# A change to a kernel

A Trainium2 kernel in raw Bass for eight cores. Each change is traced through the code before it is run; then its result is given, and at the end why.

## The inputs

From the reference program:

~~~python
kernel_name = 'mk_conv_seq_d2_conv_nchw512_66f062'
~~~

The reference program's inputs, by name, type and shape, before any split over the cores:

~~~text
x: float32 [8, 512, 32, 32]
L0_conv_gn_w: float32 [512]
L0_conv_gn_b: float32 [512]
L0_conv_qkv_w: float32 [1536, 512]
L0_conv_qkv_b: float32 [1536]
L0_conv_proj_w: float32 [512, 512]
L0_conv_proj_b: float32 [512]
L1_conv_w_qkv: float32 [512, 1536]
L1_conv_b_qkv: float32 [1536]
L1_conv_w_proj: float32 [512, 512]
L1_conv_b_proj: float32 [512]
~~~

## The kernel

This version passes the check below.

~~~python
from contextlib import ExitStack
import concourse.bass as bass
from concourse import mybir
F32 = mybir.dt.float32
F32R = mybir.dt.float32r
ALU = mybir.AluOpType
ACT = mybir.ActivationFunctionType
AX_X = mybir.AxisListType.X
P = 128
LAYERS = 2
HEADS = 8
PAIRS = HEADS // 2
BANK = 512
GROUPS = 32
EPS = 1e-6
HI, LO = 0, 1
QUAD = 32
K_ORDER = (0, 2, 1, 3)
STEPS = 8 * PAIRS
SLOTS = 3
QUARTERS = 4 * PAIRS
BY_PE = 1
SHUFFLED = QUARTERS - BY_PE
def schedule(layer):
    items = [[] for _ in range(STEPS)]
    for p in range(PAIRS):
        for quarter in range(4):
            step = 8 * p + 2 * quarter + 5
            for part in range(2):
                if step + 2 + part < STEPS - 1:
                    items[step + 2 + part].append(("proj", p, quarter, part))
    for step, item in ((0, ("v", 0, 1)), (1, ("v", 0, 2)), (1, ("v", 0, 3)), (2, ("k", 1, 0)),
                       (3, ("k", 1, 1)), (3, ("q", 1, 0)), (4, ("q", 1, 1)), (5, ("v", 1, 0)), (6, ("v", 1, 1)), (8, ("v", 1, 2)),
                       (10, ("k", 2, 0)), (12, ("k", 2, 1)), (14, ("q", 2, 0)), (16, ("v", 1, 3)), (18, ("q", 2, 1)),
                       (20, ("k", 3, 0)), (22, ("k", 3, 1)), (22, ("q", 3, 0)), (24, ("q", 3, 1))):
        items[step].append(item)
    for p in range(PAIRS):
        for quarter in range(4):
            step = 8 * p + 2 * quarter + 5
            if step < STEPS - 1:
                items[step].append(("pv", p, quarter))
    return items
FIRST_K, FIRST_Q, SECOND_K = ("k", 0, 0), ("q", 0, 0), ("k", 0, 1)
BETWEEN = [("q", 0, 1), ("v", 0, 0)]
END_A = [("pv", 3, 1), ("turn", 60), ("proj", 3, 0, 0), ("turn", 61), ("proj", 3, 0, 1), ("turn", 62), ("turn", 63),
         ("proj", 3, 1, 0), ("proj", 3, 1, 1)]
END_B = [("pv", 3, 3), ("pv", 3, 2)]
END_C = [("proj", 3, 3, 0), ("proj", 3, 3, 1), ("proj", 3, 2, 0), ("proj", 3, 2, 1)]
WEIGHTS = [("k", 1, 0), ("q", 1, 1), ("v", 2, 3), ("v", 3, 4), ("o", 0, 5), ("k", 2, 6), ("q", 2, 8), ("o", 1, 11),
           ("k", 3, 13), ("o", 2, 18), ("q", 3, 19), ("v", 4, 20), ("v", 5, 21), ("k", 4, 24), ("q", 4, 25), ("o", 3, 27)]
def group_banks():
    order = [(0, ("norm", "mean")), (0, ("norm", "var")), (0, FIRST_K), (0, FIRST_Q), (0, SECOND_K)]
    for layer in range(LAYERS):
        order += [(layer, key) for key in BETWEEN]
        order += [(layer, key) for step in schedule(layer) for key in step]
        order += [(layer, key) for key in END_A + END_B + END_C]
        if layer + 1 < LAYERS:
            order += [(layer + 1, FIRST_K), (layer + 1, FIRST_Q), (layer + 1, SECOND_K)]
    return {key: n % 2 for n, key in enumerate(found for found in order if found[1][0] != "turn")}
def build(nc, x, w, b, gn, pb, y):
    C, T = x.shape
    KC = C // P
    D = C // HEADS
    SCALE = float(D) ** -0.5
    HALF = T // 2
    NC8 = T // P
    NB = T // QUAD
    assert D == 64 and KC == 4 and PAIRS == 4 and HALF == BANK and NC8 == 8
    with ExitStack() as ctx:
        def sb(name, shape, dt=F32):
            return ctx.enter_context(nc.sbuf_tensor(name, shape, dt))
        def sem(name):
            return ctx.enter_context(nc.semaphore(name))
        xs = sb("xs", [P, 2, KC, T], F32R)
        acc = sb("acc", [P, KC, T])
        wt = {n: sb(f"w_{n}", [P, 2, KC, P], F32R) for n in "qk"}
        wv = sb("w_v", [P, 2, KC, 2 * P], F32R)
        wo = [sb(f"w_o{i}", [P, 2, KC, P], F32R) for i in range(2)]
        stage = [sb(f"w_stage{i}", [P, KC, P]) for i in range(2)]
        qs = sb("q_heads", [P, 2, T])
        ks = sb("k_heads", [P, 2, T])
        vst = sb("v_pixels", [P, PAIRS, NC8, P])
        probs = [sb(f"probs{i}", [P, T]) for i in range(3)]
        blocks = [sb(f"probs_blocks{i}", [P, NB, 2, 2, QUAD]) for i in range(2)]
        pt = [sb(f"probs_t{i}", [P, NC8, 4, 2, 2 * QUAD]) for i in range(2)]
        o_sum = sb("o_sum", [P, 2, 256])
        o_hi = sb("o_hi", [P, 2, 256], F32R)
        ident = sb("ident", [P, P])
        o_lo = sb("o_lo", [P, 2, 256], F32R)
        averager = sb("averager", [P, P])
        bias = sb("bias", [P, LAYERS * PAIRS, 3])
        gnw = sb("gnw", [P, KC])
        gnb = sb("gnb", [P, KC])
        oscale = sb("oscale", [P, LAYERS])
        obias = sb("obias", [P, LAYERS, KC])
        stats = sb("stats", [P, KC, 2, 6])
        moments = sb("moments", [P, KC, 2])
        gmean = sb("gmean", [P, KC])
        cvar = sb("cvar", [P, KC])
        rstd = sb("rstd", [P, KC])
        power = sb("power", [P, KC])
        coef_a = sb("coef_a", [P, KC])
        coef_b = sb("coef_b", [P, KC])
        neg_max = sb("neg_max", [P, 2])
        row_sum = sb("row_sum", [P, 2])
        row_inv = sb("row_inv", [P, 8])
        ps_s = [ctx.enter_context(nc.psum_tensor(f"ps_scores{i}", [P, T], F32)) for i in range(SLOTS)]
        ps_m = [ctx.enter_context(nc.psum_tensor(f"ps_small{i}", [P, BANK], F32)) for i in range(2)]
        scores_ready = sem("scores_ready")
        max_ready = sem("max_ready")
        exp_done = sem("exp_done")
        inv_ready = sem("inv_ready")
        probs_ready = sem("probs_ready")
        blocks_ready = sem("blocks_ready")
        landed = [sem(f"landed{i}") for i in range(2)]
        pt_used = sem("pt_used")
        turned_out = [sem(f"turned_out_{name}") for name in ("act", "dve")]
        small_free = [sem(f"small_free{i}") for i in range(2)]
        to_act = sem("to_act")
        to_dve = sem("to_dve")
        o_out = sem("o_out")
        o_split = sem("o_split")
        act_own = sem("act_own")
        w_first = [sem(f"w_first{n}") for n in range(4)]
        stage_ready = [sem(f"stage_ready{i}") for i in range(2)]
        stage_used = [sem(f"stage_used{i}") for i in range(2)]
        w_hi = sem("w_hi")
        w_ready = {n: sem(f"w_ready_{n}") for n in "qkvo"}
        acc_ready = [sem(f"acc_ready{c}") for c in range(KC)]
        acc_done = sem("acc_done")
        out_ready = sem("out_ready")
        stored = sem("stored")
        dve_own = sem("dve_own")
        moments_ready = sem("moments_ready")
        var_ready = sem("var_ready")
        rstd_ready = sem("rstd_ready")
        coef_ready = sem("coef_ready")
        x_ready = [sem(f"x_ready{n}") for n in range(2)]
        x_hi = sem("x_hi")
        x_split = [[sem(f"x_split{half}_{n}") for n in range(2)] for half in range(2)]
        params = sem("params")
        const_ready = sem("const_ready")
        pool_own = sem("pool_own")
        bank = group_banks()
        steps = [schedule(layer) for layer in range(LAYERS)]
        KINDS = "qkvo"
        halves = [slice(0, HALF), slice(HALF, T)]
        OUTPUT = [halves[0], slice(3 * 256, T), slice(HALF, 3 * 256)]
        FIRST_W = [("k", 0), ("q", 0), ("v", 0), ("v", 1)]
        raw = blocks[0][:].rearrange("p j h b i -> p (j h b i)").rearrange("p (c t) -> p c t", c=KC)
        def hi_count(layer, half, c):
            return (2 * layer + half) * KC + c + 1
        def late(c):
            return c // (KC // 2)
        def first_w(n):
            return pt[0][:].rearrange("p c a h i -> p (c a h i)")[:, n * BANK:(n + 1) * BANK].rearrange("p (k m) -> p k m", k=KC)
        def w_tile(kind, pair, part):
            if kind == "v":
                return wv[:, part, :, pair % 2 * P:(pair % 2 + 1) * P]
            return wo[pair % 2][:, part] if kind == "o" else wt[kind][:, part]
        def passes(layer):
            used = [found for found in WEIGHTS if found[1] < PAIRS or layer + 1 < LAYERS]
            return [(len(WEIGHTS) * layer + n, *found) for n, found in enumerate(used)]
        every_pass = [(n, kind, layer * PAIRS + pair) for layer in range(LAYERS) for n, kind, pair, _ in passes(layer)]
        def load_stage(queue, n):
            found = [(kind, g) for m, kind, g in every_pass if m == n]
            for kind, g in found:
                queue.dma_start(stage[n % 2][:].rearrange("p k m -> p (k m)"), w[g, :, KINDS.index(kind), :]).then_inc(stage_ready[n % 2], 16)
        def landings(g):
            return 16 * 16 * len([n for n in range(g + 1) if n % QUARTERS < SHUFFLED and n % 2 == g % 2])
        def probs_of(u):
            return ks[:, 0, :] if u == 2 * STEPS - 1 else probs[u % 3][:]
        def turned_slot(layer, u):
            return ps_s[(2 * layer * STEPS + u + 1) % SLOTS]
        def turned_from(layer, u, half):
            return turned_slot(layer, u)[:, halves[half]].rearrange("p (c a i) -> p c a i", c=4, a=4)
        def turned_place(u, half):
            b, h = u // 2 % 2, u % 2
            return pt[u // 4 % 2][:, 4 * half:4 * half + 4, :, h, b * QUAD:(b + 1) * QUAD]
        def quarter_cols(quarter):
            return slice(quarter * 256, (quarter + 1) * 256)
        block = ctx.enter_context(nc.Block())
        @block.sync
        def _(sp):
            for c in range(KC):
                for half in range(2):
                    sp.dma_start(acc[:, c, halves[half]], x[c * P:(c + 1) * P, halves[half]]).then_inc(acc_ready[c], 16)
            for n, (kind, pair) in enumerate(FIRST_W):
                sp.dma_start(first_w(n).rearrange("p k m -> p (k m)"), w[pair, :, KINDS.index(kind), :]).then_inc(w_first[n], 16)
            sp.dma_start(bias[:], b.rearrange("t p j -> p t j")).then_inc(params, 16)
            sp.dma_start(gnw[:], gn[0]).then_inc(params, 16)
            sp.dma_start(gnb[:], gn[1]).then_inc(params, 16)
            sp.dma_start(obias[:], pb.rearrange("l p c -> p l c")).then_inc(params, 16)
            for n in range(2):
                load_stage(sp, n)
            def shuffle(g):
                sp.wait_ge(blocks_ready, 1).then_inc(blocks_ready, -1)
                if g > 1:
                    sp.wait_ge(pt_used, max(g - 1, g // QUARTERS * QUARTERS))
                for a in range(4):
                    for to in range(4):
                        sp.dma_start(pt[g % 2][to * QUAD:(to + 1) * QUAD, :, a, :, :].rearrange("p c h i -> p c (h i)"),
                                     blocks[g % 2][a * QUAD:(a + 1) * QUAD, to:NB:4, :, :, :].rearrange("p j h b i -> p j (h b i)")).then_inc(landed[g % 2], 16)
            for layer in range(LAYERS):
                for n in range(SHUFFLED):
                    shuffle(layer * QUARTERS + n)
            for pixels in OUTPUT:
                for c in range(KC):
                    sp.wait_ge(out_ready, 1).then_inc(out_ready, -1)
                    sp.dma_start(y[c * P:(c + 1) * P, pixels], acc[:, c, pixels]).then_inc(stored, 16)
            sp.wait_ge(stored, len(OUTPUT) * KC * 16)
        @block.tensor
        def _(pe):
            holder = {}
            def start_small(layer, key):
                n = bank[layer, key]
                pe.wait_ge(small_free[n], 1).then_inc(small_free[n], -1)
                holder[n] = (layer, key)
                return ps_m[n]
            def emptied(layer, key):
                if holder[bank[layer, key]] == (layer, key):
                    pe.wait_ge(small_free[bank[layer, key]], 1)
            def project_qk(layer, key):
                kind, pair, half = key
                fresh = kind == "k" and pair == 0
                if half == 0:
                    pe.wait_ge(w_ready[kind], 1).then_inc(w_ready[kind], -1)
                out = start_small(layer, key)
                if fresh:
                    terms = [(wl, HI, k) for k in range(KC) for wl in (HI, LO)] + [(HI, LO, k) for k in K_ORDER]
                else:
                    terms = [(wl, xl, k) for k in K_ORDER for wl, xl in ((HI, HI), (HI, LO), (LO, HI))]
                for n, (wl, xl, k) in enumerate(terms):
                    if fresh and xl == LO:
                        pe.wait_ge(x_split[half][late(k)], 1).then_inc(x_split[half][late(k)], -1)
                    elif fresh and wl == HI:
                        pe.wait_ge(x_hi, hi_count(layer, half, k))
                    last = nc.tensor.matmul(out[:], wt[kind][:, wl, k, :], xs[:, xl, k, halves[half]], start=n == 0, stop=n == len(terms) - 1)
                last.then_inc(to_act, 1)
            def project_v(layer, key):
                _, two, n = key
                if n == 0:
                    pe.wait_ge(w_ready["v"], 2).then_inc(w_ready["v"], -2)
                out = start_small(layer, key)
                terms = [(wl, xl, k) for k in K_ORDER for wl, xl in ((HI, HI), (LO, HI), (HI, LO))]
                for i in range(2):
                    pixels = slice((2 * n + i) * P, (2 * n + i + 1) * P)
                    for m, (wl, xl, k) in enumerate(terms):
                        last = nc.tensor.matmul(out[:, i * 256:(i + 1) * 256], xs[:, xl, k, pixels], wv[:, wl, k, :], start=m == 0, stop=m == len(terms) - 1)
                last.then_inc(to_act, 1)
            def scores(layer, step):
                p, qb = divmod(step, NC8)
                if qb == 0:
                    for key in (("k", p, 0), ("k", p, 1), ("q", p, 0)):
                        emptied(layer, key)
                if qb == NC8 // 2:
                    emptied(layer, ("q", p, 1))
                first = 2 * (layer * STEPS + step)
                if first + 1 >= SLOTS:
                    pe.wait_ge(exp_done, first + 2 - SLOTS)
                for half in range(2):
                    for h in range(2):
                        rows = slice(h * D, (h + 1) * D)
                        last = nc.tensor.matmul(ps_s[(first + h) % SLOTS][:, halves[half]], qs[rows, p % 2, qb * P:(qb + 1) * P], ks[rows, p % 2, halves[half]],
                                                start=True, stop=True)
                        if half == 1:
                            last.then_inc(scores_ready, 1)
            def turn_unit(layer, u):
                n = 2 * layer * STEPS + u
                pe.wait_ge(probs_ready, n + 1)
                if u % 4 < 3:
                    pe.wait_ge(exp_done, n + 2)
                else:
                    for done in turned_out:
                        pe.wait_ge(done, 4 * layer + 1)
                for half in range(2):
                    for c in range(4 * half, 4 * half + 4):
                        last = nc.tensor.transpose(turned_slot(layer, u)[:, c * P:(c + 1) * P], probs_of(u)[:, c * P:(c + 1) * P], ident[:])
                    last.then_inc(to_dve if half else to_act, 1)
            def attend(layer, key):
                _, p, quarter = key
                n = 4 * p + quarter
                if n < SHUFFLED:
                    pe.wait_ge(landed[quarter % 2], landings(QUARTERS * layer + n))
                else:
                    for done in turned_out:
                        pe.wait_ge(done, 4 * (layer + 1))
                out = start_small(layer, key)
                for c in range(NC8):
                    for h in range(2):
                        last = nc.tensor.matmul(out[h * D:(h + 1) * D, 0:256], vst[:, p, c, h * D:(h + 1) * D], pt[quarter % 2][:, c, :, h, :].rearrange("p a (b i) -> p b a i", b=2),
                                                start=c == 0, stop=c == NC8 - 1)
                last.then_inc(to_act, 1)
            def project_out(layer, key):
                _, p, quarter, part = key
                if quarter == 0 and part == 0:
                    pe.wait_ge(w_ready["o"], 1).then_inc(w_ready["o"], -1)
                if part == 0:
                    pe.wait_ge(o_split, 1).then_inc(o_split, -1)
                out = start_small(layer, key)
                for i in range(2):
                    for n, (wl, o) in enumerate(((HI, o_hi), (HI, o_lo), (LO, o_hi))):
                        last = nc.tensor.matmul(out[:, i * 256:(i + 1) * 256], wo[p % 2][:, wl, 2 * part + i, :], o[:, quarter % 2, :], start=n == 0, stop=n == 2)
                last.then_inc(to_dve, 1)
            def group_mean(key):
                pe.wait_ge(moments_ready, 1).then_inc(moments_ready, -1)
                out = start_small(0, key)
                nc.tensor.matmul(out[:, 0:2 * KC], averager[:], moments[:].rearrange("p c s -> p (c s)"), start=True, stop=True).then_inc(to_dve, 1)
            def group_var(key):
                pe.wait_ge(moments_ready, 1).then_inc(moments_ready, -1)
                out = start_small(0, key)
                nc.tensor.matmul(out[:, 0:KC], averager[:], cvar[:], start=True, stop=True).then_inc(to_dve, 1)
            def run(layer, key):
                if key[0] in "qk":
                    project_qk(layer, key)
                elif key[0] == "v":
                    project_v(layer, key)
                elif key[0] == "turn":
                    turn_unit(layer, key[1])
                elif key[0] == "pv":
                    attend(layer, key)
                else:
                    project_out(layer, key)
            pe.wait_ge(const_ready, 1)
            group_mean(("norm", "mean"))
            group_var(("norm", "var"))
            for key in (FIRST_K, FIRST_Q, SECOND_K):
                run(0, key)
            for layer in range(LAYERS):
                scores(layer, 0)
                for key in BETWEEN:
                    run(layer, key)
                for step in range(STEPS):
                    if step + 1 < STEPS:
                        scores(layer, step + 1)
                    for key in steps[layer][step]:
                        run(layer, key)
                for key in END_A + END_B + END_C:
                    run(layer, key)
                if layer + 1 < LAYERS:
                    for key in (FIRST_K, FIRST_Q, SECOND_K):
                        run(layer + 1, key)
        @block.scalar
        def _(act):
            def bias_at(layer, pair, j):
                return bias[:, layer * PAIRS + pair, j:j + 1]
            def own(instruction):
                instruction.then_inc(act_own, 1)
                act.wait_ge(act_own, 1).then_inc(act_own, -1)
            def exps(layer, u):
                n = 2 * layer * STEPS + u
                act.wait_ge(max_ready, 1).then_inc(max_ready, -1)
                nc.scalar.activation(probs_of(u), ps_s[n % SLOTS][:], ACT.Exp, bias=neg_max[:, u % 2:u % 2 + 1],
                                     accum_out=row_sum[:, u % 2:u % 2 + 1]).then_inc(exp_done, 1)
            def keep_qk(layer, key):
                kind, pair, half = key
                n = bank[layer, key]
                act.wait_ge(to_act, 1).then_inc(to_act, -1)
                nc.scalar.activation((qs if kind == "q" else ks)[:, pair % 2, halves[half]], ps_m[n][:], ACT.Identity, bias=bias_at(layer, pair, "qk".index(kind)),
                                     scale=SCALE if kind == "q" else 1.0).then_inc(small_free[n], 1)
            def keep_v(layer, key):
                _, two, i = key
                n = bank[layer, key]
                act.wait_ge(to_act, 1).then_inc(to_act, -1)
                nc.scalar.activation(vst[:, 2 * two:2 * two + 2, 2 * i:2 * i + 2, :].rearrange("p r c m -> p c r m"),
                                     ps_m[n][:].rearrange("p (c r m) -> p c r m", c=2, r=2), ACT.Copy).then_inc(small_free[n], 1)
            def keep_o(layer, key):
                _, p, quarter = key
                n = bank[layer, key]
                act.wait_ge(to_act, 1).then_inc(to_act, -1)
                act.sem_inc(pt_used, 1)
                nc.scalar.activation(o_hi[:, quarter % 2, :], ps_m[n][:, 0:256], ACT.Identity, bias=bias_at(layer, p, 2))
                own(nc.scalar.activation(o_sum[:, quarter % 2, :], ps_m[n][:, 0:256], ACT.Identity, bias=bias_at(layer, p, 2)))
                act.sem_inc(small_free[n], 1)
                act.sem_inc(o_out, 1)
            def keep_turned(layer, u):
                act.wait_ge(to_act, 1).then_inc(to_act, -1)
                nc.scalar.activation(turned_place(u, 0), turned_from(layer, u, 0), ACT.Copy).then_inc(turned_out[0], 1)
            def take(layer, key):
                if key[0] in "qk":
                    keep_qk(layer, key)
                elif key[0] == "v":
                    keep_v(layer, key)
                elif key[0] == "pv":
                    keep_o(layer, key)
                elif key[0] == "turn":
                    keep_turned(layer, key[1])
            def finish(layer, pixels, c):
                act.wait_ge(acc_done, 1).then_inc(acc_done, -1)
                nc.scalar.activation(acc[:, c, pixels], acc[:, c, pixels], ACT.Identity, bias=obias[:, layer, c:c + 1],
                                     scale=oscale[:, layer:layer + 1]).then_inc(out_ready if layer + 1 == LAYERS else x_ready[late(c)], 1)
            def normalise(half, c):
                nc.scalar.activation(raw[:, c, halves[half]], acc[:, c, halves[half]], ACT.Identity, bias=coef_b[:, c:c + 1], scale=coef_a[:, c:c + 1]).then_inc(x_ready[late(c)], 1)
            def round_w(kind, pair, source):
                nc.scalar.activation(w_tile(kind, pair, HI), source, ACT.Copy).then_inc(w_hi, 1)
            def next_stage(n):
                act.wait_ge(stage_used[n % 2], 1).then_inc(stage_used[n % 2], -1)
                load_stage(act, n + 2)
            for n, (kind, pair) in enumerate(FIRST_W):
                act.wait_ge(w_first[n], 16)
                round_w(kind, pair, first_w(n))
            act.wait_ge(coef_ready, 1)
            for half in range(2):
                for c in range(KC):
                    normalise(half, c)
            for key in (FIRST_K, FIRST_Q, SECOND_K):
                take(0, key)
            for layer in range(LAYERS):
                before = BETWEEN
                for step in range(STEPS):
                    inputs = [key for key in before if key[0] in "qkv"]
                    exps(layer, 2 * step)
                    for key in inputs[:1]:
                        take(layer, key)
                    exps(layer, 2 * step + 1)
                    for key in inputs[1:] + [key for key in before if key[0] == "pv"]:
                        take(layer, key)
                    for n, kind, pair, at in passes(layer):
                        if at + 1 == step:
                            next_stage(n)
                    for n, kind, pair, at in passes(layer):
                        if at == step:
                            act.wait_ge(stage_ready[n % 2], 16).then_inc(stage_ready[n % 2], -16)
                            round_w(kind, pair, stage[n % 2][:])
                    before = steps[layer][step]
                for key in before + END_A:
                    take(layer, key)
                for c in range(KC):
                    finish(layer, halves[0], c)
                for key in END_B:
                    take(layer, key)
                for pixels in (halves[1:] if layer + 1 < LAYERS else OUTPUT[1:]):
                    for c in range(KC):
                        finish(layer, pixels, c)
                if layer + 1 < LAYERS:
                    for key in (FIRST_K, FIRST_Q, SECOND_K):
                        take(layer + 1, key)
        @block.vector
        def _(dve):
            def own(instruction):
                instruction.then_inc(dve_own, 1)
                dve.wait_ge(dve_own, 1).then_inc(dve_own, -1)
            def maxima(layer, u):
                dve.wait_ge(scores_ready, 1).then_inc(scores_ready, -1)
                nc.vector.tensor_reduce(neg_max[:, u % 2:u % 2 + 1], ps_s[(2 * layer * STEPS + u) % SLOTS][:], AX_X, ALU.max, negate=True).then_inc(max_ready, 1)
            def inverse(layer, u):
                dve.wait_ge(exp_done, 2 * layer * STEPS + u + 1)
                nc.vector.reciprocal(row_inv[:, u % 8:u % 8 + 1], row_sum[:, u % 2:u % 2 + 1]).then_inc(inv_ready, 1)
            def turn(layer, u):
                if u >= 4 * SHUFFLED:
                    return
                g = layer * QUARTERS + u // 4
                if u % 4 == 0 and g > 1:
                    dve.wait_ge(landed[g % 2], landings(g - 2))
                dve.wait_ge(probs_ready, 2 * layer * STEPS + u + 1)
                done = nc.vector.transpose(blocks[g % 2][:, :, u % 2, u // 2 % 2, :], probs_of(u).rearrange("p (j i) -> p j i", i=QUAD))
                if u % 4 == 3:
                    done.then_inc(blocks_ready, 1)
            def add_projection(layer, key):
                _, p, quarter, part = key
                n = bank[layer, key]
                dve.wait_ge(to_dve, 1).then_inc(to_dve, -1)
                at = acc[:, 2 * part:2 * part + 2, quarter_cols(quarter)]
                add = nc.vector.tensor_tensor(at, ps_m[n][:].rearrange("p (c q) -> p c q", c=2), at, ALU.add)
                if p == PAIRS - 1 and quarter in ((1, 2, 3) if layer + 1 == LAYERS else (1, 2)):
                    own(add)
                    dve.sem_inc(small_free[n], 1)
                    dve.sem_inc(acc_done, 2)
                else:
                    add.then_inc(small_free[n], 1)
            def keep_turned(layer, u):
                dve.wait_ge(to_dve, 1).then_inc(to_dve, -1)
                nc.vector.tensor_copy(turned_place(u, 1), turned_from(layer, u, 1)).then_inc(turned_out[1], 1)
            def take(layer, key):
                if key[0] == "proj":
                    add_projection(layer, key)
                elif key[0] == "turn":
                    keep_turned(layer, key[1])
            def channel_stats(n):
                c, half = n // 2, n % 2
                nc.vector.bn_stats(stats[:, c, half, :], acc[:, c, half * HALF:(half + 1) * HALF]).then_inc(dve_own, 1)
            def channel_moments():
                dve.wait_ge(dve_own, 2 * KC).then_inc(dve_own, -2 * KC)
                for c in range(KC):
                    last = nc.vector.bn_aggr(moments[:, c, :], stats[:, c])
                last.then_inc(moments_ready, 1)
            def last_step():
                dve.wait_ge(dve_own, 1).then_inc(dve_own, -1)
            def group_mean():
                dve.wait_ge(to_dve, 1).then_inc(to_dve, -1)
                n = bank[0, ("norm", "mean")]
                own(nc.vector.tensor_copy(gmean[:], ps_m[n][:, 0:2 * KC].rearrange("p (c s) -> p c s", s=2)[:, :, 0]))
                dve.sem_inc(small_free[n], 1)
            def deviation():
                nc.vector.tensor_tensor(cvar[:], moments[:, :, 0], gmean[:], ALU.subtract).then_inc(dve_own, 1)
            def deviation_squared():
                last_step()
                nc.vector.tensor_tensor(cvar[:], cvar[:], cvar[:], ALU.mult).then_inc(dve_own, 1)
            def channel_variance():
                last_step()
                nc.vector.tensor_tensor(cvar[:], cvar[:], moments[:, :, 1], ALU.add).then_inc(moments_ready, 1)
            def group_variance():
                dve.wait_ge(to_dve, 1).then_inc(to_dve, -1)
                n = bank[0, ("norm", "var")]
                own(nc.vector.tensor_scalar(rstd[:], ps_m[n][:, 0:KC], EPS, None, ALU.add))
                dve.sem_inc(small_free[n], 1)
                dve.sem_inc(var_ready, 1)
            def coefficients():
                dve.wait_ge(rstd_ready, 1)
                nc.vector.tensor_tensor(coef_a[:], rstd[:], gnw[:], ALU.mult).then_inc(dve_own, 1)
                last_step()
                nc.vector.tensor_tensor(coef_b[:], gmean[:], coef_a[:], ALU.mult).then_inc(dve_own, 1)
                last_step()
                nc.vector.tensor_tensor(coef_b[:], gnb[:], coef_b[:], ALU.subtract).then_inc(coef_ready, 1)
            def split_first(half, c):
                nc.vector.tensor_scalar(xs[:, HI, c, halves[half]], acc[:, c, halves[half]], coef_a[:, c:c + 1], coef_b[:, c:c + 1],
                                        ALU.mult, ALU.add).then_inc(x_hi, 1)
            def split_hi(half, c):
                dve.wait_ge(x_ready[late(c)], 1).then_inc(x_ready[late(c)], -1)
                nc.vector.tensor_copy(xs[:, HI, c, halves[half]], acc[:, c, halves[half]]).then_inc(x_hi, 1)
            def rest_x(layer, half, c, source):
                dve.wait_ge(x_hi, hi_count(layer, half, c))
                nc.vector.tensor_tensor(xs[:, LO, c, halves[half]], source[:, c, halves[half]], xs[:, HI, c, halves[half]].bitcast(F32), ALU.subtract).then_inc(x_split[half][1], 1)
            nc.vector.memset(oscale[:, 0:1], 2.0 ** -0.5)
            own(nc.vector.memset(oscale[:, 1:2], 1.0))
            for n in range(2):
                dve.sem_inc(small_free[n], 1)
            for c in range(KC):
                dve.wait_ge(acc_ready[c], 32)
                channel_stats(2 * c)
                channel_stats(2 * c + 1)
            channel_moments()
            group_mean()
            deviation()
            deviation_squared()
            channel_variance()
            group_variance()
            dve.wait_ge(params, 64)
            coefficients()
            own(nc.vector.tensor_scalar(bias[:, :, 0], bias[:, :, 0], SCALE, None, ALU.mult))
            own(nc.vector.tensor_scalar(obias[:, 0, :], obias[:, 0, :], oscale[:, 0:1], None, ALU.mult))
            for half in range(2):
                for c in range(KC):
                    split_first(half, c)
                for c in range(KC // 2, KC):
                    dve.wait_ge(x_ready[1], 1).then_inc(x_ready[1], -1)
                    rest_x(0, half, c, raw)
            for layer in range(LAYERS):
                before = []
                for step in range(STEPS):
                    projections = [key for key in before if key[0] == "proj"]
                    maxima(layer, 2 * step)
                    if step:
                        inverse(layer, 2 * step - 1)
                        turn(layer, 2 * step - 2)
                    for key in projections:
                        add_projection(layer, key)
                    maxima(layer, 2 * step + 1)
                    inverse(layer, 2 * step)
                    if step:
                        turn(layer, 2 * step - 1)
                    before = steps[layer][step]
                inverse(layer, 2 * STEPS - 1)
                for key in before + END_A:
                    take(layer, key)
                if layer + 1 < LAYERS:
                    for c in range(KC):
                        split_hi(0, c)
                    for c in range(KC // 2, KC):
                        rest_x(layer + 1, 0, c, acc)
                for key in END_C:
                    take(layer, key)
                if layer + 1 < LAYERS:
                    for c in range(KC):
                        split_hi(1, c)
                    for c in range(KC // 2, KC):
                        rest_x(layer + 1, 1, c, acc)
        @block.gpsimd
        def _(pool):
            def own(instruction):
                instruction.then_inc(pool_own, 1)
                pool.wait_ge(pool_own, 1).then_inc(pool_own, -1)
            def scale_probs(layer, u):
                pool.wait_ge(inv_ready, 1).then_inc(inv_ready, -1)
                nc.gpsimd.tensor_tensor(probs_of(u), probs_of(u), row_inv[:, u % 8:u % 8 + 1].to_broadcast([P, T]), ALU.mult).then_inc(probs_ready, 1)
            def rest_x(layer, half, c, source):
                pool.wait_ge(x_hi, hi_count(layer, half, c))
                nc.gpsimd.tensor_tensor(xs[:, LO, c, halves[half]], source[:, c, halves[half]], xs[:, HI, c, halves[half]].bitcast(F32), ALU.subtract).then_inc(x_split[half][0], 1)
            def rest_w(kind, pair, source):
                pool.wait_ge(w_hi, 1).then_inc(w_hi, -1)
                own(nc.gpsimd.tensor_tensor(w_tile(kind, pair, LO), source, w_tile(kind, pair, HI).bitcast(F32), ALU.subtract))
                pool.sem_inc(w_ready[kind], 1)
            def rest_o(quarter):
                pool.wait_ge(o_out, 1).then_inc(o_out, -1)
                nc.gpsimd.tensor_tensor(o_lo[:, quarter % 2, :], o_sum[:, quarter % 2, :], o_hi[:, quarter % 2, :].bitcast(F32), ALU.subtract).then_inc(o_split, 1)
            def inverse_root():
                pool.wait_ge(var_ready, 1).then_inc(var_ready, -1)
                nc.gpsimd.tensor_tensor(rstd[:], rstd[:], power[:], ALU.pow).then_inc(rstd_ready, 1)
            per_group = C // GROUPS
            own(nc.gpsimd.memset(ident[:], 0.0))
            nc.gpsimd.affine_select(out=ident[:], in_=ident[:], compare_op=ALU.not_equal, fill=1.0, base=0, pattern=[[-1, P]], channel_multiplier=1)
            own(nc.gpsimd.memset(averager[:], 1.0 / per_group))
            by_group = averager[:].rearrange("p (g m) -> p g m", m=per_group)
            own(nc.gpsimd.affine_select(out=by_group, in_=by_group, compare_op=ALU.is_ge, fill=0.0, base=0,
                                        pattern=[[-per_group, P // per_group], [0, per_group]], channel_multiplier=1))
            nc.gpsimd.affine_select(out=by_group, in_=by_group, compare_op=ALU.is_ge, fill=0.0, base=per_group - 1,
                                    pattern=[[per_group, P // per_group], [0, per_group]], channel_multiplier=-1).then_inc(const_ready, 1)
            own(nc.gpsimd.memset(power[:], -0.5))
            inverse_root()
            for n, (kind, pair) in enumerate(FIRST_W[:2]):
                rest_w(kind, pair, first_w(n))
            for half in range(2):
                for c in range(KC // 2):
                    pool.wait_ge(x_ready[0], 1).then_inc(x_ready[0], -1)
                    rest_x(0, half, c, raw)
            for n, (kind, pair) in enumerate(FIRST_W[2:]):
                rest_w(kind, pair, first_w(2 + n))
            for layer in range(LAYERS):
                before = []
                for step in range(STEPS):
                    scale_probs(layer, 2 * step)
                    scale_probs(layer, 2 * step + 1)
                    for key in before:
                        if key[0] == "pv":
                            rest_o(key[2])
                    for n, kind, pair, at in passes(layer):
                        if at == step:
                            rest_w(kind, pair, stage[n % 2][:])
                            pool.sem_inc(stage_used[n % 2], 1)
                    before = steps[layer][step]
                for key in before + END_A:
                    if key[0] == "pv":
                        rest_o(key[2])
                if layer + 1 < LAYERS:
                    for c in range(KC // 2):
                        rest_x(layer + 1, 0, c, acc)
                for key in END_B:
                    rest_o(key[2])
                if layer + 1 < LAYERS:
                    for c in range(KC // 2):
                        rest_x(layer + 1, 1, c, acc)
def kernel(x, L0_conv_gn_w, L0_conv_gn_b, L0_conv_qkv_w, L0_conv_qkv_b, L0_conv_proj_w, L0_conv_proj_b,
           L1_conv_w_qkv, L1_conv_b_qkv, L1_conv_w_proj, L1_conv_b_proj):
    import numpy as np
    import concourse.bacc as bacc
    from concourse.bass_utils import run_bass_kernel_spmd
    B, C, H, W = x.shape
    pairs, d = HEADS // 2, C // HEADS
    def lay_in(w_in, w_out):
        q = np.asarray(w_in).reshape(C // P, P, pairs, 2, 3, d).transpose(2, 1, 4, 0, 3, 5).reshape(pairs, P, 3, C)
        o = np.asarray(w_out).reshape(pairs, P, 1, C)
        return np.concatenate([q, o], 2)
    def lay_bias(v):
        return np.asarray(v).reshape(pairs, 2, 3, d).transpose(0, 1, 3, 2).reshape(pairs, P, 3)
    def lay_channels(v):
        return np.asarray(v).reshape(C // P, P).T
    arrays = {
        "w": np.concatenate([lay_in(np.asarray(L0_conv_qkv_w).T, np.asarray(L0_conv_proj_w).T), lay_in(L1_conv_w_qkv, L1_conv_w_proj)]),
        "b": np.concatenate([lay_bias(L0_conv_qkv_b), lay_bias(L1_conv_b_qkv)]),
        "gn": np.stack([lay_channels(L0_conv_gn_w), lay_channels(L0_conv_gn_b)]),
        "pb": np.stack([lay_channels(L0_conv_proj_b), lay_channels(L1_conv_b_proj)]),
    }
    arrays = {k: np.ascontiguousarray(a) for k, a in arrays.items()}
    images = np.ascontiguousarray(np.asarray(x).reshape(B, C, H * W))
    cores = [{"x": images[i], **arrays} for i in range(B)]
    nc = bacc.Bacc("TRN2", target_bir_lowering=False, num_devices=1)
    aps = [nc.dram_tensor(n, a.shape, mybir.dt.from_np(a.dtype), kind="ExternalInput").ap() for n, a in cores[0].items()]
    y = nc.dram_tensor("y", (C, H * W), F32, kind="ExternalOutput").ap()
    build(nc, *aps, y)
    r = run_bass_kernel_spmd(nc, cores, core_ids=list(range(B)))
    return np.stack([r.results[i]["y"] for i in range(B)]).reshape(B, C, H, W)
~~~

## The check

Each version is built for the chip and then run in the instruction-level simulator with its race detector on. The run must end, and the outputs must be finite and agree with the reference within bounds. A version can fail by a data race, a semaphore race, a deadlock, NaN or inf, wrong values, a read of memory that it has not written, or a refusal by the build. The simulator fills memory that was never written with NaN and refuses most reads of bytes that still belong to an earlier tile.

## Change 1, to the kernel above

~~~diff
--- before.py
+++ after.py
@@ -29,10 +29,10 @@
             for part in range(2):
                 if step + 2 + part < STEPS - 1:
                     items[step + 2 + part].append(("proj", p, quarter, part))
-    for step, item in ((0, ("v", 0, 1)), (1, ("v", 0, 2)), (1, ("v", 0, 3)), (2, ("k", 1, 0)),
-                       (3, ("k", 1, 1)), (3, ("q", 1, 0)), (4, ("q", 1, 1)), (5, ("v", 1, 0)), (6, ("v", 1, 1)), (8, ("v", 1, 2)),
-                       (10, ("k", 2, 0)), (12, ("k", 2, 1)), (14, ("q", 2, 0)), (16, ("v", 1, 3)), (18, ("q", 2, 1)),
-                       (20, ("k", 3, 0)), (22, ("k", 3, 1)), (22, ("q", 3, 0)), (24, ("q", 3, 1))):
+    for step, item in ((0, ("v", 0, 1)), (1, ("v", 0, 2)), (2, ("v", 0, 3)), (2, ("k", 1, 0)), (3, ("k", 1, 1)), (4, ("q", 1, 0)),
+                       (5, ("v", 1, 0)), (6, ("v", 1, 1)), (6, ("q", 1, 1)), (8, ("v", 1, 2)), (10, ("k", 2, 0)), (12, ("k", 2, 1)),
+                       (13, ("v", 1, 3)), (14, ("q", 2, 0)), (16, ("q", 2, 1)), (18, ("k", 3, 0)), (20, ("k", 3, 1)),
+                       (21, ("q", 3, 0)), (24, ("q", 3, 1))):
         items[step].append(item)
     for p in range(PAIRS):
         for quarter in range(4):
@@ -46,8 +46,14 @@
          ("proj", 3, 1, 0), ("proj", 3, 1, 1)]
 END_B = [("pv", 3, 3), ("pv", 3, 2)]
 END_C = [("proj", 3, 3, 0), ("proj", 3, 3, 1), ("proj", 3, 2, 0), ("proj", 3, 2, 1)]
-WEIGHTS = [("k", 1, 0), ("q", 1, 1), ("v", 2, 3), ("v", 3, 4), ("o", 0, 5), ("k", 2, 6), ("q", 2, 8), ("o", 1, 11),
-           ("k", 3, 13), ("o", 2, 18), ("q", 3, 19), ("v", 4, 20), ("v", 5, 21), ("k", 4, 24), ("q", 4, 25), ("o", 3, 27)]
+WEIGHTS = [("k", 1, 0), ("q", 1, 2), ("v", 2, 3), ("v", 3, 4), ("o", 0, 5), ("k", 2, 7), ("q", 2, 8), ("o", 1, 11),
+           ("k", 3, 13), ("q", 3, 17), ("o", 2, 18), ("v", 4, 20), ("v", 5, 21), ("k", 4, 24), ("q", 4, 25), ("o", 3, 27)]
+def split_order():
+    order = []
+    for layer in range(LAYERS):
+        order += [(layer, key, "dve") for key in (FIRST_K, FIRST_Q, SECOND_K)]
+        order += [(layer, key, "pool") for key in BETWEEN + [key for step in schedule(layer) for key in step] if key[0] in "qk"]
+    return order
 def group_banks():
     order = [(0, ("norm", "mean")), (0, ("norm", "var")), (0, FIRST_K), (0, FIRST_Q), (0, SECOND_K)]
     for layer in range(LAYERS):
@@ -77,9 +83,11 @@
         wv = sb("w_v", [P, 2, KC, 2 * P], F32R)
         wo = [sb(f"w_o{i}", [P, 2, KC, P], F32R) for i in range(2)]
         stage = [sb(f"w_stage{i}", [P, KC, P]) for i in range(2)]
-        qs = sb("q_heads", [P, 2, T])
-        ks = sb("k_heads", [P, 2, T])
+        qs = sb("q_heads", [P, 2, T], F32R)
+        ks = sb("k_heads", [P, 2, 2, T], F32R)
+        qk_sum = sb("qk_sum", [P, 2, BANK])
         vst = sb("v_pixels", [P, PAIRS, NC8, P])
+        last_probs = sb("probs_last", [P, T])
         probs = [sb(f"probs{i}", [P, T]) for i in range(3)]
         blocks = [sb(f"probs_blocks{i}", [P, NB, 2, 2, QUAD]) for i in range(2)]
         pt = [sb(f"probs_t{i}", [P, NC8, 4, 2, 2 * QUAD]) for i in range(2)]
@@ -119,6 +127,8 @@
         to_act = sem("to_act")
         to_dve = sem("to_dve")
         o_out = sem("o_out")
+        qk_out = {name: sem(f"qk_out_{name}") for name in ("pool", "dve")}
+        qk_split = {name: sem(f"qk_split_{name}") for name in ("pool", "dve")}
         o_split = sem("o_split")
         act_own = sem("act_own")
         w_first = [sem(f"w_first{n}") for n in range(4)]
@@ -143,6 +153,7 @@
         pool_own = sem("pool_own")
         bank = group_banks()
         steps = [schedule(layer) for layer in range(LAYERS)]
+        splits = split_order()
         KINDS = "qkvo"
         halves = [slice(0, HALF), slice(HALF, T)]
         OUTPUT = [halves[0], slice(3 * 256, T), slice(HALF, 3 * 256)]
@@ -150,6 +161,14 @@
         raw = blocks[0][:].rearrange("p j h b i -> p (j h b i)").rearrange("p (c t) -> p c t", c=KC)
         def hi_count(layer, half, c):
             return (2 * layer + half) * KC + c + 1
+        def split_place(layer, key):
+            return [place for place, found in enumerate(splits) if found[:2] == (layer, key)][0]
+        def split_done(place):
+            engine = splits[place][2]
+            return engine, len([found for found in splits[:place + 1] if found[2] == engine])
+        def qk_half(key, part):
+            kind, pair, half = key
+            return (qs[:, part] if kind == "q" else ks[:, pair % 2, part])[:, halves[half]]
         def late(c):
             return c // (KC // 2)
         def first_w(n):
@@ -169,7 +188,7 @@
         def landings(g):
             return 16 * 16 * len([n for n in range(g + 1) if n % QUARTERS < SHUFFLED and n % 2 == g % 2])
         def probs_of(u):
-            return ks[:, 0, :] if u == 2 * STEPS - 1 else probs[u % 3][:]
+            return last_probs[:] if u == 2 * STEPS - 1 else probs[u % 3][:]
         def turned_slot(layer, u):
             return ps_s[(2 * layer * STEPS + u + 1) % SLOTS]
         def turned_from(layer, u, half):
@@ -250,21 +269,21 @@
                 last.then_inc(to_act, 1)
             def scores(layer, step):
                 p, qb = divmod(step, NC8)
-                if qb == 0:
-                    for key in (("k", p, 0), ("k", p, 1), ("q", p, 0)):
-                        emptied(layer, key)
-                if qb == NC8 // 2:
-                    emptied(layer, ("q", p, 1))
+                used = [("k", p, 0), ("k", p, 1), ("q", p, 0)] if qb == 0 else [("q", p, 1)] if qb == NC8 // 2 else []
+                for key in used:
+                    engine, count = split_done(split_place(layer, key))
+                    pe.wait_ge(qk_split[engine], count)
                 first = 2 * (layer * STEPS + step)
                 if first + 1 >= SLOTS:
                     pe.wait_ge(exp_done, first + 2 - SLOTS)
                 for half in range(2):
-                    for h in range(2):
-                        rows = slice(h * D, (h + 1) * D)
-                        last = nc.tensor.matmul(ps_s[(first + h) % SLOTS][:, halves[half]], qs[rows, p % 2, qb * P:(qb + 1) * P], ks[rows, p % 2, halves[half]],
-                                                start=True, stop=True)
-                        if half == 1:
-                            last.then_inc(scores_ready, 1)
+                    for n, (ql, kl) in enumerate(((HI, HI), (HI, LO), (LO, HI))):
+                        for h in range(2):
+                            rows = slice(h * D, (h + 1) * D)
+                            last = nc.tensor.matmul(ps_s[(first + h) % SLOTS][:, halves[half]], qs[rows, ql, qb * P:(qb + 1) * P], ks[rows, p % 2, kl, halves[half]],
+                                                    start=n == 0, stop=n == 2)
+                            if half == 1 and n == 2:
+                                last.then_inc(scores_ready, 1)
             def turn_unit(layer, u):
                 n = 2 * layer * STEPS + u
                 pe.wait_ge(probs_ready, n + 1)
@@ -355,9 +374,16 @@
             def keep_qk(layer, key):
                 kind, pair, half = key
                 n = bank[layer, key]
+                place = split_place(layer, key)
                 act.wait_ge(to_act, 1).then_inc(to_act, -1)
-                nc.scalar.activation((qs if kind == "q" else ks)[:, pair % 2, halves[half]], ps_m[n][:], ACT.Identity, bias=bias_at(layer, pair, "qk".index(kind)),
-                                     scale=SCALE if kind == "q" else 1.0).then_inc(small_free[n], 1)
+                if place > 1:
+                    engine, count = split_done(place - 2)
+                    act.wait_ge(qk_split[engine], count)
+                for to in (qk_half(key, HI), qk_sum[:, place % 2, :]):
+                    done = nc.scalar.activation(to, ps_m[n][:], ACT.Identity, bias=bias_at(layer, pair, "qk".index(kind)), scale=SCALE if kind == "q" else 1.0)
+                own(done)
+                act.sem_inc(small_free[n], 1)
+                act.sem_inc(qk_out[splits[place][2]], 1)
             def keep_v(layer, key):
                 _, two, i = key
                 n = bank[layer, key]
@@ -471,6 +497,9 @@
             def keep_turned(layer, u):
                 dve.wait_ge(to_dve, 1).then_inc(to_dve, -1)
                 nc.vector.tensor_copy(turned_place(u, 1), turned_from(layer, u, 1)).then_inc(turned_out[1], 1)
+            def rest_qk(layer, key):
+                dve.wait_ge(qk_out["dve"], 1).then_inc(qk_out["dve"], -1)
+                nc.vector.tensor_tensor(qk_half(key, LO), qk_sum[:, split_place(layer, key) % 2, :], qk_half(key, HI).bitcast(F32), ALU.subtract).then_inc(qk_split["dve"], 1)
             def take(layer, key):
                 if key[0] == "proj":
                     add_projection(layer, key)
@@ -545,6 +574,8 @@
                 for c in range(KC // 2, KC):
                     dve.wait_ge(x_ready[1], 1).then_inc(x_ready[1], -1)
                     rest_x(0, half, c, raw)
+            for key in (FIRST_K, FIRST_Q, SECOND_K):
+                rest_qk(0, key)
             for layer in range(LAYERS):
                 before = []
                 for step in range(STEPS):
@@ -575,6 +606,8 @@
                         split_hi(1, c)
                     for c in range(KC // 2, KC):
                         rest_x(layer + 1, 1, c, acc)
+                    for key in (FIRST_K, FIRST_Q, SECOND_K):
+                        rest_qk(layer + 1, key)
         @block.gpsimd
         def _(pool):
             def own(instruction):
@@ -590,6 +623,9 @@
                 pool.wait_ge(w_hi, 1).then_inc(w_hi, -1)
                 own(nc.gpsimd.tensor_tensor(w_tile(kind, pair, LO), source, w_tile(kind, pair, HI).bitcast(F32), ALU.subtract))
                 pool.sem_inc(w_ready[kind], 1)
+            def rest_qk(layer, key):
+                pool.wait_ge(qk_out["pool"], 1).then_inc(qk_out["pool"], -1)
+                nc.gpsimd.tensor_tensor(qk_half(key, LO), qk_sum[:, split_place(layer, key) % 2, :], qk_half(key, HI).bitcast(F32), ALU.subtract).then_inc(qk_split["pool"], 1)
             def rest_o(quarter):
                 pool.wait_ge(o_out, 1).then_inc(o_out, -1)
                 nc.gpsimd.tensor_tensor(o_lo[:, quarter % 2, :], o_sum[:, quarter % 2, :], o_hi[:, quarter % 2, :].bitcast(F32), ALU.subtract).then_inc(o_split, 1)
@@ -616,10 +652,13 @@
             for n, (kind, pair) in enumerate(FIRST_W[2:]):
                 rest_w(kind, pair, first_w(2 + n))
             for layer in range(LAYERS):
-                before = []
+                before = BETWEEN
                 for step in range(STEPS):
                     scale_probs(layer, 2 * step)
                     scale_probs(layer, 2 * step + 1)
+                    for key in before:
+                        if key[0] in "qk":
+                            rest_qk(layer, key)
                     for key in before:
                         if key[0] == "pv":
                             rest_o(key[2])
~~~

### Trace

1. The diff, hunk by hunk.
 - `schedule`: new steps for the q/k/v keys; `("q", 1, 0)` at 4, `("q", 1, 1)` at 6, `("v", 1, 3)` at 13, `("q", 2, 0)` at 14, `("q", 2, 1)` at 16, `("q", 3, 0)` at 21.
 - `WEIGHTS`: q1 at 2, k2 at 7, q3 at 17 and before o2.
 - `split_order`: list of q/k keys with the engine that makes the low part.
 - Buffers: `qs` becomes F32R with dim 1 now the part; `ks` gains a part dim; `qk_sum` and `last_probs` are new.
 - Semaphores `qk_out` and `qk_split`, two each; helpers `split_place`, `split_done`, `qk_half`; `probs_of(31)` goes to `last_probs`.
 - `scores`: waits on `qk_split` replace `emptied`; three products per half.
 - `keep_qk`: two activations, a wait for place - 2, `own`, two `sem_inc`.
 - DVE: `rest_qk` for the three first keys, before layer 0 and after layer 0's END_C. Pool: `rest_qk` for the others, after both `scale_probs` of a step; `before` starts as BETWEEN.

2. Space, in bytes per partition: xs 32768, acc 16384, wt 8192, wv 8192, wo 8192, stage 4096, qs 8192, ks 16384, qk_sum 4096, vst 16384, last_probs 4096, probs 12288, blocks 32768, pt 32768, the three o tiles 6144, ident and averager 1024. That is 211968. The small tiles (bias 96, stats 192, fourteen others of at most 32) add 536, or 736 if each is rounded to 32. The total is 212504 to 212704 against 208 KiB = 212992, the usable amount the Trainium skill's SBUF page gives approximately. It fits, narrowly; coarser rounding is not visible in the printed lines. Four more semaphores leave the count near 57.

3. Is `qs`, now one pair deep, overwritten while still read? Half 0 of pair p is read by scores 8p to 8p+3, half 1 by 8p+4 to 8p+7. q(1,0) runs on PE at step 4, after scores(5), so scores 0..3 precede its matmuls. q(1,1) at step 6 follows scores(7). q(2,0) at 14 follows scores(15); q(2,1) at 16 follows scores 15; q(3,0) at 21 follows scores 19; q(3,1) at 24 follows scores 23. Matmuls complete in program order (TensorE page), and ACT writes only after `act.wait_ge(to_act, 1)`, which the later projection increments. The low part comes after ACT through `qk_out`. `ks` slot 0 gets k(2,0) at step 10, after scores 7. No overwrite race.

4. `qk_sum` has two slots by place. Places run 0,1,2 (dve), 3 = q(0,1), 4 = k(1,0), 5 = k(1,1), 6 = q(1,0), 7 = q(1,1), 8, 9 = k(2,·), 10 = q(2,0), up to 15, and layer 1 begins at 16. `if place > 1: engine, count = split_done(place - 2)` makes ACT wait for the former reader of the same slot. ACT takes keys in that same order. The counts are cumulative and never lowered, so each has one meaning. Place 17 waits for place 15, pool count 13. That closes the slot reuse.

5. `keep_qk` reads the bank twice, and `own(done)` waits for the second; ACT is strict FIFO (PSUM page). Only then come `small_free` and `qk_out`. Low parts are read from and written to SBUF with two SBUF inputs at partition 0, legal on Pool and DVE. `ks[rows, p % 2, kl, ...]` and `qs[rows, ql, ...]` both start at partition 0 or 64, matching. Each score half accumulates n = 0,1,2 with start at 0; the two heads go to different slots, hence different banks.

6. Weights. q1 is rounded at ACT step 2, after q(0,1) was taken at step 0. k2 at 7 comes after k(1,1), taken at 4. q2 at 8 comes after q(1,1), taken at step 7. q3 at 17 follows the take of q(2,1) in that same step. v2 at step 3 follows the take of v(0,3) in step 3. Projections come later than their passes: q(1,0) at 4 against 2, k(2,0) at 10 against 7, k(3,0) at 18 against 13, q(3,0) at 21 against 17. Sound.

7. Does ACT's wait for place - 2 block on Pool? Pool's `rest_qk` of a key from `steps[s-1]` comes after `scale_probs(2s+1)`. Keys fall at steps BETWEEN, 2, 3, 4, 6, 10, 12, 14, ..., at most one per step, so place - 2 was taken at least two ACT steps earlier. No block there for first trips.

8. Now PE's new wait: does a score tile wait on a low part that Pool can make only after that score? For a key in `steps[s-1]`, Pool must first pass `scale_probs(2s+1)`, which waits `inv_ready` from `inverse(2s+1)`. DVE issues that one in its step s+1, behind `maxima(2s+2)`:
 `maxima(layer, 2 * step)` then `if step: inverse(layer, 2 * step - 1)`.
 `maxima(2s+2)` waits `scores_ready` from scores(s+1). So a low part for a key at step t = s-1 needs scores(t+2) already issued.
 - scores(4) needs q(0,1), treated as t = -1: it needs scores(1). Good.
 - scores(8) needs q(1,0), t = 4: needs scores(6). Good.
 - scores(12) needs q(1,1), t = 6: needs scores(8). Good.
 - scores(16) needs q(2,0), t = 14: needs scores(16). This is a cycle.

9. The cycle in numbers, layer 0. PE step 14: scores(15), then q(2,0). PE step 15 begins with scores(16): p = 2, qb = 0, so `used` holds k(2,0), k(2,1), q(2,0). q(2,0) is place 10, pool count 8 (places 3..10), so `pe.wait_ge(qk_split["pool"], 8)`. Scores 0..15 have given 32 `scores_ready`, all taken by maxima 0..31. DVE step 16 stands at `maxima(32)`, with no increment until scores(16). `inverse(31)` is behind it in DVE order. Pool step 15 has done `scale_probs(30)`, from inverse(30) in DVE step 15, and stands at `scale_probs(31)`, waiting `inv_ready`. `rest_qk(q(2,0))` is behind that, so the pool count stays 7.

10. Can anything break it? Pool is the only engine that increments `qk_split["pool"]`; the DVE `rest_qk` calls serve only first keys. ACT's `exps(31)` and the keep of q(2,0) in its step 15 finish and then ACT waits at `max_ready` for u = 32. SP's remaining shuffle needs `blocks_ready` from `turn(31)`, in DVE step 16 too. No other `inv_ready` source exists. The engines stop.

11. Remaining places: scores(20) needs q(2,1), t = 16, so scores(18), fine; scores(24) needs q(3,0), t = 21, so scores(23), fine; scores(28) needs q(3,1), t = 24, fine. Only scores(16) closes the loop.

12. Weighing: space is tight but adds up; the buffer reuse is ordered. The PE, DVE and Pool cycle at scores(16) of layer 0 is met on every schedule, since it rests on program order and counts alone. The forecast is that the run stops there, before any output is stored.

Verdict before the run: it deadlocks (chance of passing: 4 in 100).

### Result

The version deadlocked.

~~~text
DeadlockException: Deadlock detected!
simulate(): machine quiescent with 5 timeline(s) still parked — deadlock:
  Core 0: DVE waits for PE, PE waits for PL, PL waits for DVE.
  Core 0: DVE is stuck at I-4723 (EventSemaphore, just before kernel.py:471): scores_ready (Sem100) is 0 and must be >= 1. PE I-1389 (Matmult, kernel.py:283) would add 1, but comes 11 instructions after I-1378, where PE is stuck; 95 more instructions would add to it.
  Core 0: PE is stuck at I-1378 (EventSemaphore, just before kernel.py:283): qk_split_pool (Sem118) is 7 and must be >= 8. PL I-5677 (TensorTensor, kernel.py:628) would add 1, but comes 3 instructions after I-5674, where PL is stuck; 18 more instructions would add to it.
  Core 0: PL is stuck at I-5674 (EventSemaphore, just before kernel.py:618): inv_ready (Sem103) is 0 and must be >= 1. DVE I-4726 (Reciprocal, kernel.py:474) would add 1, but comes 2 instructions after I-4723, where DVE is stuck; 96 more instructions would add to it.
  Core 0: SP is stuck at I-194 (EventSemaphore, just before kernel.py:221): blocks_ready (Sem105) is 0 and must be >= 1. DVE I-4736 (StreamTranspose, kernel.py:482) would add 1, but comes 9 instructions after I-4723, where DVE is stuck; 22 more instructions would add to it.
  Core 0: ACT is stuck at I-3766 (EventSemaphore, just before kernel.py:372): max_ready (Sem101) is 0 and must be >= 1. DVE I-4724 (TensorReduce, kernel.py:471) would add 1, but comes 1 instruction after I-4723, where DVE is stuck; 95 more instructions would add to it.
~~~

## Trying a fix

Steps 8 and 9 of the trace found this fault: PE waits at `scores(16)` for `qk_split_pool` 8 and sees 7, Pool waits for `inv_ready`, DVE for `scores_ready`. `("q", 2, 0)` at step 14 is one step too late; it needs step 13 or earlier, with `("v", 1, 3)` exchanged into 14.

~~~diff
--- before.py
+++ after.py
@@ -32,5 +32,5 @@
     for step, item in ((0, ("v", 0, 1)), (1, ("v", 0, 2)), (2, ("v", 0, 3)), (2, ("k", 1, 0)), (3, ("k", 1, 1)), (4, ("q", 1, 0)),
                        (5, ("v", 1, 0)), (6, ("v", 1, 1)), (6, ("q", 1, 1)), (8, ("v", 1, 2)), (10, ("k", 2, 0)), (12, ("k", 2, 1)),
-                       (13, ("v", 1, 3)), (14, ("q", 2, 0)), (16, ("q", 2, 1)), (18, ("k", 3, 0)), (20, ("k", 3, 1)),
+                       (13, ("q", 2, 0)), (14, ("v", 1, 3)), (16, ("q", 2, 1)), (18, ("k", 3, 0)), (20, ("k", 3, 1)),
                        (21, ("q", 3, 0)), (24, ("q", 3, 1))):
         items[step].append(item)
~~~

At step 13 the low part needs only scores(15), issued before scores(16). Its `qs` half was last read by scores(11), its weights come at pass 8, and place 10 is unchanged. `("v", 1, 3)` at 14 still precedes its reader at 21 and the `wv` overwrite at 20. Banks are renumbered from the schedule. The other first uses keep a step of margin. The risk left is a hidden race, the narrow SBUF total or wrong values after this stop. Chance of passing: 85 in 100.

The patched version passed the check.

The run confirms that keying `("q", 2, 0)` one step earlier ends the stop and that no other fault fails the check; the patched version was not run on a chip. The patch cures the fault and gives up only that key's place in the schedule, exchanged with `("v", 1, 3)`. "it needs step 13 or earlier" holds only while Pool keeps `rest_qk` behind both `scale_probs` calls; their order is another place to mend. "its weights come at pass 8": that is step 8, and the pass is number 6, counted from 0.

## Why change 1 failed

The deciding rule comes from the code: each queue meets its waits in program order, so a low part keyed at step t needs scores(t+2), which must come before the step that consumes it. Before the change `emptied` waited only for ACT to release the bank, and that rested on no later score. A chip would hang on the same waits (not run).

The trace in hindsight. Steps 8 and 9 decided it and hold: the rule for a key's low part, then its use on `("q", 2, 0)`. Step 10's parked `blocks_ready` and `max_ready` also match the message. Two loose ends change nothing: step 1 lists `("q", 2, 0)` at 14 among the new steps, although the diff leaves that key at step 14, and it writes `probs_of(31)`, although `last_probs` serves `u == 2 * STEPS - 1`, which is 63. The closest other cases of step 11 hold. The patched version keeps the same allocations, so step 2's doubt about the tight space total is settled for the build. The `qs` and `qk_sum` reuse that steps 3 and 4 closed also stands: the key now at step 13 still follows the last scores that read its half.

To carry over. When a matmul starts to wait on a result that another engine makes inside a software-pipelined loop, work out which later score step that result's queue position depends on, and compare it with the consuming step for every key, above all those scheduled just before use.
